# A change to a kernel

A Trainium2 kernel in raw Bass. Each change is traced through the code before it is run; then its result is given, and at the end why.

## The inputs

The reference program's inputs, by name, type and shape:

~~~text
x: float32 [16, 64, 128, 128]
L0_conv_bias: float32 [1, 64, 1, 1]
L0_conv_up_filter: float32 [12, 12]
L0_conv_dn_filter: float32 [12, 12]
L1_conv_ln1_w: float32 [1, 64, 1, 1]
L1_conv_ln1_b: float32 [1, 64, 1, 1]
L1_conv_pw1_w: float32 [128, 64]
L1_conv_pw1_b: float32 [128]
L1_conv_dw_w: float32 [128, 1, 3, 3]
L1_conv_dw_b: float32 [128]
L1_conv_sca_w: float32 [64, 64]
L1_conv_sca_b: float32 [64]
L1_conv_pw2_w: float32 [64, 64]
L1_conv_pw2_b: float32 [64]
L1_conv_ln2_w: float32 [1, 64, 1, 1]
L1_conv_ln2_b: float32 [1, 64, 1, 1]
L1_conv_pw3_w: float32 [128, 64]
L1_conv_pw3_b: float32 [128]
L1_conv_pw4_w: float32 [64, 64]
L1_conv_pw4_b: float32 [64]
L1_conv_beta1: float32 [1, 64, 1, 1]
L1_conv_beta2: float32 [1, 64, 1, 1]
~~~

## The kernel

This version passes the check below. Parts that the changes do not touch are left out, as marked.

~~~python
from contextlib import ExitStack
import concourse.bass as bass
from concourse import mybir
F32 = mybir.dt.float32
F32R = mybir.dt.float32r
I32 = mybir.dt.int32
ALU = mybir.AluOpType
ACT = mybir.ActivationFunctionType
AX = mybir.AxisListType
P = 128
UP = 2 * P
TAPS = 12
# ... lines 13 to 19 left out
def build(nc, x, bias, up_filter, dn_filter, ln1_w, ln1_b, pw1_w, pw1_b, dw_w, dw_b, sca_w, sca_b,
          pw2_w, pw2_b, ln2_w, ln2_b, pw3_w, pw3_b, pw4_w, pw4_b, beta1, beta2, out):
    B, C, H, W = x.shape
# ... lines 23 to 26 left out
    HALF = HW // 2
    CHUNK_ROWS = 16
    CHUNKS = H // CHUNK_ROWS
    BLOCK_ROWS = 4
    BLOCKS = CHUNK_ROWS // BLOCK_ROWS
    N = BLOCK_ROWS * W
    TAIL = HALF // N
    l0_out = nc.dram_tensor("l0_out", [IMGS, H, W], F32, kind="Internal").ap()
    x_rows = x.rearrange("b c h w -> h (b c) w")
    l0_rows = l0_out.rearrange("n h w -> h n w")
    l0_half = l0_out.rearrange("n (s r) w -> s n (r w)", s=2)
    out_half = out.rearrange("b c (s r) w -> s (b c) (r w)", s=2)
    with ExitStack() as ctx:
        def sb(name, shape, dt=F32):
            return ctx.enter_context(nc.sbuf_tensor(name, shape, dt))
        def sem(name):
            return ctx.enter_context(nc.semaphore(name))
        bank = [ctx.enter_context(nc.psum_tensor(f"bank{i}", [P, 512], F32)) for i in range(8)]
# ... lines 45 to 48 left out
        factor = sb("factor", [P, 4, TAPS + 2])
        pairs = sb("pairs", [P, 4, PAIRS])
        fits = sb("fits", [P, 4])
# ... lines 52 to 65 stand in the diff
            for d in dims.values():
                n *= d
            at = used.get(id(home), 0)
            used[id(home)] = at + n
            assert at + n <= home.shape[-1]
            return home[:, at:at + n].rearrange(pattern, **dims)
        res_home = res[:, :]
        split_home = split[:, :, :, :].rearrange("p s r w -> p (s r w)")
        paired_home = paired[:, :, :, :].rearrange("p s r w -> p (s r w)")
        raw = work(res_home, "p (s m w) -> p s m w", s=2, m=4, w=W)
        biased = work(res_home, "p (s m w) -> p s m w", s=2, m=4, w=W)
# ... lines 77 to 84 left out
        band2 = gate[:, 0:PAIRS * 2 * UP].rearrange("p (s o) -> p s o", s=PAIRS)
        used.clear()
        PADW = W + 6
        raw2 = work(res_home, "p (s m w) -> p s m w", s=2, m=4, w=W)
        x_pad = work(res_home, "p (s m w) -> p s m w", s=2, m=4, w=PADW)
        z_pad = work(res_home, "p (s q r m w) -> p s q r m w", s=2, q=2, r=2, m=4, w=PADW)
        y2 = work(res_home, "p (s m w) -> p s m w", s=2, m=4, w=W)
        rawc = sb("rawc", [P, 2, CHUNK_ROWS + 2, W])
        masked2 = rawc[:, :, :, :].rearrange("p s r w -> p (s r w)")[:, 0:PAIRS * UP].rearrange(
# ... lines 94 to 106 stand in the diff
        diag_of = sb("diag_of", [P, P], I32)
        part_of = sb("part_of", [P, P], I32)
        w_nat = sb("w_nat", [P, 5, 2, C])
        w_tap = sb("w_tap", [P, 2, C])
# ... lines 111 to 115 left out
        edge_top = sb("edge_top", [P, W])
        edge_bottom = sb("edge_bottom", [P, W])
        wbd2 = sb("wbd2", [P, P])
        wbd2_b = sb("wbd2_b", [P, P])
        wbd3 = sb("wbd3", [P, 2, P])
# ... lines 121 to 126 stand in the diff
        stats1 = sb("stats1", [P, TAIL, 6])
        stats2 = sb("stats2", [P, TAIL, 6])
        mv = sb("mv", [P, 2])
# ... lines 130 to 133 left out
        gsum = sb("gsum", [P, CHUNKS * BLOCKS // 2])
# ... lines 135 to 172 left out
        g_stored = [sem(f"g_stored{i}") for i in range(2)]
        pe_prep = sem("pe_prep")
        w1_ready = sem("w1_ready")
# ... lines 176 to 182 stand in the diff
        split_done = sem("split_done")
        conv_done = sem("conv_done")
        tgate_ready = sem("tgate_ready")
        gate_done = sem("gate_done")
        bn1_done = sem("bn1_done")
# ... lines 188 to 194 left out
        ln1_ready = sem("ln1_ready")
        ln2_ready = sem("ln2_ready")
        gtot_ready = sem("gtot_ready")
# ... lines 198 to 203 stand in the diff
        b3_done = sem("b3_done")
        w3_ready = sem("w3_ready")
        u2_done = sem("u2_done")
        u1_done = sem("u1_done")
        tgate2_ready = sem("tgate2_ready")
        gate2_ready = sem("gate2_ready")
        pw4_done = sem("pw4_done")
        sum_ready = sem("sum_ready")
        outb_ready = sem("outb_ready")
        out_stored = [sem(f"out_stored{i}") for i in range(2)]
# ... lines 214 to 240 left out
        def each_batch(eng, batch):
            batch(0, True, False, B > 1)
            if B > 2:
                batch(1, True, True, True)
            if B > 3:
                with eng.Fori(0, B - 3) as i:
                    batch(i + 2, True, True, True)
            if B > 1:
                batch(B - 1, True, True, False)
            batch(B, False, True, False)
        SLOTS = CHUNKS * BLOCKS
        PW2_AT = 1
# ... lines 253 to 259 stand in the diff
        def _(sp):
            for f, src in enumerate((up_filter, dn_filter)):
                sp.dma_start(filt[:, f, :, :].rearrange("p a b -> p (a b)"),
                             src.rearrange("a b -> (a b)").partition_broadcast(P)).then_inc(filt_landed, 16)
            sp.dma_start(bias_bc[:, 0, :],
                         bias.rearrange("a c h w -> (a c h w)").partition_broadcast(P)).then_inc(filt_landed, 16)
            def load(u, slot, wait):
                if wait:
                    sp.wait_ge(x_biased, u - 1)
                sp.dma_start(raw[:, slot, :, :], x_rows[:, bass.ds(u * 4, 4), :]).then_inc(x_landed[slot], 16)
            def store(u, slot):
                sp.wait_ge(y_ready, u * 2 + 2)
                sp.dma_start(l0_rows[:, bass.ds(u * 4, 4), :], y[:, slot, :, :]).then_inc(y_stored[slot], 16)
            def separable():
# ... lines 274 to 284 left out
                for slot in range(2):
                    sp.wait_ge(y_stored[slot], 16 * (UNITS // 2))
            def general():
                def unit(u, slot, now, before):
                    if now:
                        if not (isinstance(u, int) and u < 2):
                            sp.wait_ge(g_biased, u - 1)
                        sp.dma_start(raw2[:, slot, :, :], x_rows[:, bass.ds(u * 4, 4), :]
                                     ).then_inc(g_landed[slot], 16)
                    if before:
                        sp.wait_ge(g_y_ready, u)
                        sp.dma_start(l0_rows[:, bass.ds(u * 4 - 4, 4), :], y2[:, 1 - slot, :, :]
                                     ).then_inc(g_stored[1 - slot], 16)
                each_unit(sp, unit, True)
                for slot in range(2):
                    sp.wait_ge(g_stored[slot], 16 * (UNITS // 2))
            by_rank(sp, separable, general)
# ... lines 302 to 318 stand in the diff
                row = 0 if c == 0 else c * CHUNK_ROWS - 1
                for s in range(2):
                    sp.dma_start(rawc[64 * s:64 * s + 64, slot, lo:lo + n, :],
                                 l0_out[bass.ds(b * C, C), row:row + n, :]).then_inc(chunk_landed[slot], 16)
            def load_res(b, q):
                if not (isinstance(b, int) and b == 0):
                    sp.wait_ge(sum_ready, b * TAIL - TAIL + q * 4 + 4)
                    sp.sem_inc(sp_waited, 1)
                for s in range(2):
                    sp.dma_start(res[64 * s:64 * s + 64, q * 4 * N:(q + 1) * 4 * N],
                                 l0_half[s, bass.ds(b * C, C), q * 4 * N:(q + 1) * 4 * N]
# ... lines 330 to 339 stand in the diff
                for c in range(CHUNKS):
                    if conv and c + 2 < CHUNKS:
                        load_chunk(b, c + 2, c % 2)
# ... lines 343 to 363 stand in the diff
                                               (UP + P, P, P + PAD_LO, -2, 1)):
                pool.iota(tap_of[:, lo:lo + n], [[step, n]], base=base,
                          channel_multiplier=per_row).then_inc(tap_index, 1)
# ... lines 367 to 371 left out
            pool.memset(wbd4[:, :], 0.0).then_inc(tap_index, 1)
            pool.wait_ge(filt_landed, 48)
            for b in range(1, B):
                pool.tensor_copy(bias_bc[:, b, :], bias_bc[:, 0, :]).then_inc(bias_spread, 1)
            if B > 1:
                pool.wait_ge(bias_spread, B - 1)
            bias_flat = bias_bc[:, :, :].rearrange("p b c -> p (b c)")
            def separable():
                def unit(u, slot, now, before):
                    pool.wait_ge(x_landed[slot], (u - slot) * 8 + 16)
                    pool.tensor_tensor(biased[:, slot, :, :], raw[:, slot, :, :],
                                       bias_flat[:, bass.ds(u * 4, 4)].unsqueeze(2).to_broadcast([P, 4, W]),
                                       ALU.add).then_inc(x_biased, 1)
                    pool.wait_ge(x_hi_ready, u + 1)
                    pool.tensor_tensor(x_lo[:, slot, :, :], biased[:, slot, :, :], x_hi[:, slot, :, :],
                                       ALU.subtract).then_inc(x_split, 1)
                each_unit(pool, unit, False)
                pool.wait_ge(s4_done, STEPS)
            def general():
# ... lines 391 to 393 left out
                def unit(u, slot, now, before):
                    pool.wait_ge(g_landed[slot], (u - slot) * 8 + 16)
                    if not (isinstance(u, int) and u < 2):
                        pool.wait_ge(g_up_done, u * 4 - 4)
                    pool.tensor_tensor(x_pad[:, slot, :, 3:3 + W], raw2[:, slot, :, :],
                                       bias_flat[:, bass.ds(u * 4, 4)].unsqueeze(2).to_broadcast([P, 4, W]),
                                       ALU.add).then_inc(g_biased, 1)
                each_unit(pool, unit, False)
# ... lines 402 to 407 stand in the diff
                return t[:, a, lo:lo + n]
            def step(g, u, k, live):
                if live[2]:
# ... lines 411 to 414 left out
                    if not (isinstance(h, int) and h < 1):
                        pe.wait_ge(s1_out, h)
                    for m in range(2):
                        for n, (xp, wp) in enumerate(((x_hi, band_lo), (x_hi, band_hi), (x_lo, band_hi))):
# ... lines 419 to 433 left out
                if live[4]:
# ... lines 435 to 438 left out
                    acc = bank[3][:, :].rearrange("p (r m w) -> p r m w", r=2, m=2)
# ... lines 440 to 473 left out
            def general():
                pe.wait_ge(g_bands, 1)
                pe.wait_ge(g_zeroed, 2)
                def unit(u, slot, now, before):
                    if now:
                        pe.wait_ge(g_biased, u + 1)
                        for q in range(2):
                            for h in range(2):
                                acc = bank[2 * q + h]
# ... lines 483 to 485 left out
                                for t in taps:
                                    at = 3 + (t + q - 6) // 2
# ... lines 488 to 491 left out
                    if before:
# ... lines 493 to 496 left out
                        for t in range(PAIRS):
                            q = (t + 1) % 2
                            at = 3 + (t - 5 - q) // 2
                            for h in range(2):
                                mm = nc.tensor.matmul(bank[4][:, :], band2[:, t, UP + h * P:UP + (h + 1) * P],
                                                      z_pad[:, 1 - slot, q, h, :, at:at + W],
# ... lines 503 to 507 left out
            pe.wait_ge(consts_ready, 1)
            pe.wait_ge(pads_zeroed, 2)
            def conv_block(b, i):
# ... lines 511 to 518 stand in the diff
                def window(tile, t):
                    lo = BLOCK_ROWS * j + t // 3
                    return tile[:, slot, lo:lo + BLOCK_ROWS, t % 3:t % 3 + W]
                for t in range(3):
                    nc.tensor.matmul(acc[:, :], w_lo_pair[:, t, :], window(paired, t), start=(t == 0),
                                     stop=False, skip_group_check=True)
                    nc.tensor.matmul(acc[:, :], w_lo_last[:, t, :], window(paired, 6 + t), start=False,
                                     stop=False, skip_group_check=True)
                nc.tensor.matmul(acc[:, :].rearrange("p (r w) -> p r w", w=W)[:, :, 0:W:W - 1],
# ... lines 528 to 532 left out
                if i == SLOTS - 1:
                    nc.tensor.matmul(acc[:, N - W:N], corr[:, :], edge_bottom[:, :],
                                     start=False, stop=False, skip_group_check=True)
                for t in range(9):
                    mm = nc.tensor.matmul(acc[:, :], w_hi[:, t, :], window(split, t), start=False,
                                          stop=(t == 8), skip_group_check=True)
                mm.then_inc(conv_done, 1)
            def swap_stats(n):
                pe.wait_ge(mv_ready, n + 1)
# ... lines 542 to 572 stand in the diff
                        swap_stats(ln2_index(b))
                    if tail and i == FFN_AT:
                        pe.wait_ge(ln2_ready, b)
                        for o in range(2):
                            mm = nc.tensor.matmul(bank[7][:, 8 + o:9 + o], wbd3[:, o, :], ln2ab[:, 1:2],
                                                  start=True, stop=True)
                        mm.then_inc(b3_done, 1)
                    if nxt and i == LN1_AT + 2:
                        swap_stats(b * 2 + 1)
                    if conv:
                        conv_block(b, i)
                    if tail and i == 0:
                        pe.wait_ge(gtot_ready, b)
                        nc.tensor.matmul(bank[7][:, 4:5], wsca[:, :], gtot[:, :], start=True,
# ... lines 587 to 598 stand in the diff
        def _(act):
            def col_load(n, src, lo=0):
                for s in range(2):
                    act.dma_start(col[64 * s:64 * s + 64, n:n + 1], src[lo:lo + C, :]).then_inc(const_landed, 16)
# ... lines 603 to 620 left out
            def step(g, u, k, live):
                if live[0] and k % 2 == 0:
# ... lines 623 to 625 left out
                    nc.scalar.activation(x_hi[:, k // 2, :, :], biased[:, k // 2, :, :],
                                         ACT.Copy).then_inc(x_hi_ready, 1)
                if live[2]:
# ... lines 629 to 632 left out
                    nc.scalar.activation(s1_hi[:, par, :, :].rearrange("p m u -> p (m u)"), bank[0][:, :],
                                         ACT.Copy).then_inc(s1_hi_ready, 1)
                if live[3]:
                    h, par = g - 3, (k - 3) % 2
                    for c in range(2):
# ... lines 638 to 640 left out
                        nc.scalar.activation(z[:, par, c, :, :].rearrange("p m u -> p (m u)"),
                                             bank[1 + c][:, :], ACT.Copy, scale=SLOPE).then_inc(z_scaled, 1)
                if live[4]:
# ... lines 644 to 647 left out
                    nc.scalar.activation(s3_hi[:, par, :, :].rearrange("p r n -> p (r n)"), bank[3][:, :],
                                         ACT.Copy).then_inc(s3_hi_ready, 1)
            def general():
                act.wait_ge(g_zeroed, 2)
                def unit(u, slot, now, before):
                    for n in range(4):
                        q, h = n // 2, n % 2
                        act.wait_ge(g_up_done, u * 4 + n + 1)
                        if n == 0 and not (isinstance(u, int) and u < 2):
                            act.wait_ge(g_down_done, u - 1)
                        nc.scalar.activation(z_pad[:, slot, q, h, :, 3:3 + W],
                                             bank[n][:, :].rearrange("p (m w) -> p m w", w=W),
                                             ACT.Copy, scale=SLOPE).then_inc(g_scaled, 1)
                each_unit(act, unit, False)
            by_rank(act, lambda: each_step(act, step, 6), general)
# ... lines 663 to 679 stand in the diff
                if not (isinstance(b, int) and b == 0 and i < 2):
                    act.wait_ge(gate_done, n - 1)
                nc.scalar.activation(t_gate[:, i % 2, :], bank[i % 3][C:P, :], ACT.Identity,
                                     bias=col_o[C:P, 2:3]).then_inc(tgate_ready, 1)
# ... lines 684 to 689 stand in the diff
                    act.wait_ge(u2_done, n + 1)
                    if not (isinstance(b, int) and b == 0 and j < 2):
                        act.wait_ge(gate2_ready, n - 1)
                    nc.scalar.activation(t_gate2[:, j % 2, :], bank[5][:, :], ACT.Identity,
# ... lines 694 to 709 stand in the diff
                        act.wait_ge(sca_done, b)
                        nc.scalar.activation(attn[:, :], bank[7][:, 4:5], ACT.Sigmoid,
# ... lines 712 to 718 stand in the diff
                    if nxt and i == LN1_AT + 2:
                        act.wait_ge(ln1_ready, b + 2)
                        norm_chunk(b + 1, 0)
            each_batch(act, batch)
        @block.vector
        def _(dve):
            made = [0]
            def prep(ins):
                made[0] += 1
                ins.then_inc(dve_prep, 1)
                dve.wait_ge(dve_prep, made[0])
# ... lines 730 to 803 left out
            for t in range(9):
                dve.wait_ge(pe_prep, t + 1)
                prep(nc.vector.tensor_copy(w_hi[:, t, :], bank[5][:, 0:P]))
                lanes = slice(C, P) if t // 3 == 1 else slice(0, C)
                low = w_lo_last if t // 3 == 2 else w_lo_pair
                nc.vector.tensor_tensor(low[lanes, t % 3, :], bank[5][lanes, 0:P], w_hi[lanes, t, :],
                                        ALU.subtract).then_inc(w1_ready, 1)
            dve.wait_ge(pe_prep, 10)
            prep(nc.vector.tensor_copy(corr[:, :], bank[6][:, 0:P]))
            for s in range(2):
                lanes, own = slice(64 * s, 64 * s + 64), slice(64 * s, 64 * s + 64)
                for o in range(2):
                    prep(nc.vector.tensor_copy(wbd3[lanes, o, own], bank[6][lanes, P + C * o:P + C * o + C]))
# ... lines 817 to 822 stand in the diff
                                                op0=ALU.mult, op1=ALU.add))
            dve.sem_inc(consts_ready, 1)
            def step(g, u, k, live):
                if live[2]:
                    h, par = g - 2, k % 2
                    dve.wait_ge(s1_hi_ready, h + 1)
                    nc.vector.tensor_tensor(s1_lo[:, par, :, :].rearrange("p m u -> p (m u)"), bank[0][:, :],
                                            s1_hi[:, par, :, :].rearrange("p m u -> p (m u)"),
                                            ALU.subtract).then_inc(s1_out, 1)
# ... lines 832 to 837 left out
                if live[4]:
                    h, par = g - 4, k % 2
                    dve.wait_ge(s3_hi_ready, h + 1)
                    nc.vector.tensor_tensor(s3_lo[:, par, :, :].rearrange("p r n -> p (r n)"), bank[3][:, :],
                                            s3_hi[:, par, :, :].rearrange("p r n -> p (r n)"),
                                            ALU.subtract).then_inc(s3_out, 1)
                if live[5]:
# ... lines 845 to 849 left out
                    nc.vector.tensor_copy(y[:, slot, pos:pos + 2, :].rearrange("p m w -> p (m w)"),
                                          bank[4][:, 0:2 * W]).then_inc(y_ready, 1)
# ... lines 852 to 895 left out
            def norm_coefs(n, w, b_, ab, ready):
# ... lines 897 to 903 left out
                link(nc.vector.tensor_tensor(lnt[:, 0:2], mv[:, :], bank[7][:, 0:2], ALU.add))
                link(nc.vector.tensor_tensor(lnt[:, 2:3], mv[:, 0:1], bank[7][:, 0:1], ALU.subtract))
                link(nc.vector.tensor_scalar(lnt[:, 2:3], lnt[:, 2:3], lnt[:, 2:3], 0.25, ALU.mult, ALU.mult))
                link(nc.vector.tensor_scalar(lnt[:, 1:2], lnt[:, 1:2], 0.5, LN_EPS, ALU.mult, ALU.add))
                nc.vector.tensor_tensor(lnt[:, 3:4], lnt[:, 1:2], lnt[:, 2:3], ALU.add).then_inc(var_ready, 1)
                dve.wait_ge(std_ready, n + 1)
                link(nc.vector.reciprocal(lnt[:, 5:6], lnt[:, 4:5]))
                link(nc.vector.tensor_tensor(ab[:, 0:1], lnt[:, 5:6], col[:, w:w + 1], ALU.mult))
                link(nc.vector.tensor_scalar(lnt[:, 6:7], lnt[:, 0:1], -0.5, None, ALU.mult))
                link(nc.vector.tensor_tensor(lnt[:, 6:7], lnt[:, 6:7], ab[:, 0:1], ALU.mult))
# ... lines 914 to 923 stand in the diff
                lo, hi = (1 if c == 0 else 0), CHUNK_ROWS + (1 if c == CHUNKS - 1 else 2)
                if not (isinstance(b, int) and b == 0 and c < 2):
                    dve.wait_ge(conv_done, (q - 1) * BLOCKS)
                if c == 0:
                    nc.vector.memset(split[:, slot, 0, :].bitcast(F32), 0.0)
                    nc.vector.memset(paired[0:C, slot, 0, :].bitcast(F32), 0.0)
                if c == CHUNKS - 1:
                    nc.vector.memset(split[:, slot, CHUNK_ROWS + 1, :].bitcast(F32), 0.0)
                    nc.vector.memset(paired[0:C, slot, CHUNK_ROWS + 1, :].bitcast(F32), 0.0)
# ... lines 933 to 948 stand in the diff
                    in1=t_gate[:, i % 2, :], op0=ALU.add, op1=ALU.mult,
                    accum_out=gsum[lanes, at:at + 1]).then_inc(gate_done, 1)
            def pw2_pair(b, j0):
                for j in (j0, j0 + 1):
                    n = b * TAIL + j
                    dve.wait_ge(pw2_done, n + 1)
                    if j % 4 == 0:
                        dve.wait_ge(res_landed[j // 4], b * 32 + 32)
                    xb = res[:, j * N:(j + 1) * N]
                    nc.vector.scalar_tensor_tensor(out=xb, in0=bank[3 + j % 2][:, :],
                                                   scalar=col[:, BETA1:BETA1 + 1], in1=xb,
                                                   op0=ALU.mult, op1=ALU.add).then_inc(x2_ready, 1)
                for j in (j0, j0 + 1):
                    dve.wait_ge(x2_ready, b * TAIL + j + 1)
# ... lines 963 to 986 stand in the diff
            halves_stats(0, stats1)
            norm_coefs(0, LN1W, LN1B, ln1ab, ln1_ready)
            dve.wait_ge(pads_zeroed, 2)
            split_chunk(0, 0)
            def batch(b, conv, tail, nxt):
# ... lines 992 to 1001 stand in the diff
                        bn1(b + 1, i - BN1_AT)
                    if tail and PW2_AT <= i < LN2_AT:
                        pw2_pair(b - 1, 2 * (i - PW2_AT))
                    if tail and i == LN2_AT:
                        dve.wait_ge(bn2_done, b * TAIL)
                        halves_stats(ln2_index(b), stats2)
                    if tail and i == LN2_AT + 1:
                        norm_coefs(ln2_index(b), LN2W, LN2B, ln2ab, ln2_ready)
                    if tail and i == LN2_AT + 2:
                        for o in range(2):
                            nc.vector.tensor_scalar(wbd3_b[:, o, :], wbd3[:, o, :], ln2ab[:, 0:1], None, ALU.mult)
# ... lines 1013 to 1028 stand in the diff
            each_batch(dve, batch)
NAMES = ["x", "L0_conv_bias", "L0_conv_up_filter", "L0_conv_dn_filter", "L1_conv_ln1_w", "L1_conv_ln1_b",
         "L1_conv_pw1_w", "L1_conv_pw1_b", "L1_conv_dw_w", "L1_conv_dw_b", "L1_conv_sca_w", "L1_conv_sca_b",
# ... lines 1032 to 1048 left out
~~~

## The check

Each version is built for the chip and then run in the instruction-level simulator with its race detector on. The run must end, and the outputs must be finite and agree with the reference within bounds. A version can fail by a data race, a semaphore race, a deadlock, NaN or inf, wrong values, a read of memory that it has not written, or a refusal by the build. The simulator fills memory that was never written with NaN and refuses most reads of bytes that still belong to an earlier tile.

## Change 1, to the kernel above

~~~diff
--- before.py
+++ after.py
@@ -52,14 +52,17 @@
         is_rank1 = sb("is_rank1", [P, 1], I32)
         BAND = 2 * UP
         tap_of = sb("tap_of", [P, BAND], I32)
-        band = sb("band", [P, 2, BAND])
-        band_hi = sb("band_hi", [P, 2, BAND], F32R)
-        band_lo = sb("band_lo", [P, 2, BAND], F32R)
         res = sb("res", [P, HALF])
         gate = sb("gate", [P, HALF])
         split = sb("split", [P, 2, CHUNK_ROWS + 2, W + 2], F32R)
         paired = sb("paired", [P, 2, CHUNK_ROWS + 2, W + 2], F32R)
         masked = gate[:, 0:PAIRS * BAND].rearrange("p (t o) -> p t o", t=PAIRS)
+        t_out = sb("t_out", [P, 2, 2, N])
+        part = sb("part", [P, 4, 2, N], F32R)
+        band = t_out[:, :, :, :].rearrange("p a b n -> p (a b n)")[:, 0:2 * BAND].rearrange(
+            "p (a o) -> p a o", a=2)
+        band_hi, band_lo = (part[:, s, :, :].rearrange("p h n -> p (h n)").rearrange("p (a o) -> p a o", a=2)
+                            for s in range(2))
         used = {}
         def work(home, pattern, **dims):
             n = 1
@@ -94,13 +97,12 @@
             "p (t o) -> p t o", t=PAIRS)
         bias_bc = rawc[:, :, :, :].rearrange("p s r w -> p (s r w)")[:, PAIRS * UP:PAIRS * UP + IMGS].rearrange(
             "p (b c) -> p b c", b=B)
-        stage = sb("stage", [P, 2, 4 * N])
+        stage = sb("stage", [P, 2, 2 * N])
         w_hi = sb("w_hi", [P, 9, P], F32R)
         w_lo_pair = sb("w_lo_pair", [P, 3, P], F32R)
         w_lo_last = sb("w_lo_last", [P, 3, P], F32R)
         t_gate = sb("t_gate", [C, 2, N])
         t_gate2 = sb("t_gate2", [P, 2, N])
-        t_out = sb("t_out", [P, 2, 4, N])
         gate2 = sb("gate2", [P, 2, N])
         ident = sb("ident", [P, P])
         swap = sb("swap", [P, P])
@@ -121,6 +123,9 @@
         wbd3_b = sb("wbd3_b", [P, 2, P])
         wbd4 = sb("wbd4", [P, P])
         wsca = sb("wsca", [P, P])
+        w2_part = sb("w2_part", [P, 2, P], F32R)
+        w3_part = sb("w3_part", [P, 2, 2, P], F32R)
+        w4_part = sb("w4_part", [P, 2, P], F32R)
         col = sb("col", [P, 16])
         LN1W, LN1B, SCAB, PW2B, LN2W, LN2B, PW3B1, PW3B2, PW4B, BETA1, BETA2, OUTB = range(12)
         col_o = sb("col_o", [P, 4])
@@ -176,7 +181,8 @@
         res_landed = [sem(f"res_landed{i}") for i in range(4)]
         stage_landed = [sem(f"stage_landed{i}") for i in range(2)]
         pads_zeroed = sem("pads_zeroed")
-        pair_done = sem("pair_done")
+        pair_top = sem("pair_top")
+        pair_bottom = sem("pair_bottom")
         chunk_landed = [sem(f"chunk_landed{i}") for i in range(2)]
         chunk_normed = sem("chunk_normed")
         split_hi = sem("split_hi")
@@ -198,6 +204,12 @@
         sca_done = sem("sca_done")
         attn_ready = sem("attn_ready")
         w2_ready = sem("w2_ready")
+        gate_hi_ready = sem("gate_hi_ready")
+        gate_parts = sem("gate_parts")
+        x2_hi_ready = sem("x2_hi_ready")
+        x2_parts = sem("x2_parts")
+        gate2_hi_ready = sem("gate2_hi_ready")
+        gate2_parts = sem("gate2_parts")
         pw2_done = sem("pw2_done")
         x2_ready = sem("x2_ready")
         bn2_done = sem("bn2_done")
@@ -253,7 +265,9 @@
         LN2_AT = PW2_AT + TAIL // 2
         FFN_AT = LN2_AT + 3
         BN1_AT = BLOCKS
-        LN1_AT = SLOTS - 4
+        LN1_AT = SLOTS - 8
+        SPLIT_AT = SLOTS - BLOCKS
+        PIECES = ((0, 6), (6, 12), (12, CHUNK_ROWS + 2))
         def ln2_index(b):
             return 2 * b if not (isinstance(b, int) and b == B) else 2 * B - 1
         @block.sync
@@ -302,17 +316,18 @@
             def load_stage(b, q):
                 slot = q % 2
                 if not (isinstance(b, int) and b == 0 and q < 2):
-                    sp.wait_ge(bn1_done, b * TAIL + q * 4 - 4)
+                    sp.wait_ge(bn1_done, b * TAIL + q * 2 - 2)
                     sp.sem_inc(sp_waited, 1)
                 for s in range(2):
                     sp.dma_start(stage[64 * s:64 * s + 64, slot, :],
-                                 l0_half[s, bass.ds(b * C, C), q * 4 * N:(q + 1) * 4 * N]
+                                 l0_half[s, bass.ds(b * C, C), q * 2 * N:(q + 1) * 2 * N]
                                  ).then_inc(stage_landed[slot], 16)
             def load_chunk(b, c, slot, wait=True):
                 q = b * CHUNKS + c
                 if wait:
-                    sp.wait_ge(split_done, q - 1)
-                    sp.wait_ge(pair_done, q - 1)
+                    sp.wait_ge(split_done, (q - 1) * len(PIECES))
+                    sp.wait_ge(pair_top, q - 1)
+                    sp.wait_ge(pair_bottom, q - 1)
                     sp.sem_inc(sp_waited, 1)
                 lo = 1 if c == 0 else 0
                 n = CHUNK_ROWS + 2 - lo - (1 if c == CHUNKS - 1 else 0)
@@ -330,10 +345,10 @@
                                  ).then_inc(res_landed[q], 16)
             def store_out(b, q):
                 slot = q % 2
-                sp.wait_ge(outb_ready, b * TAIL + q * 4 + 4)
+                sp.wait_ge(outb_ready, b * TAIL + q * 2 + 2)
                 sp.sem_inc(sp_waited, 1)
                 for s in range(2):
-                    sp.dma_start(out_half[s, bass.ds(b * C, C), q * 4 * N:(q + 1) * 4 * N],
+                    sp.dma_start(out_half[s, bass.ds(b * C, C), q * 2 * N:(q + 1) * 2 * N],
                                  t_out[64 * s:64 * s + 64, slot, :, :].rearrange("p a n -> p (a n)")
                                  ).then_inc(out_stored[slot], 16)
             def batch(b, conv, tail, nxt):
@@ -343,21 +358,23 @@
                     elif nxt and c + 2 >= CHUNKS:
                         load_chunk(b + 1, c + 2 - CHUNKS, c % 2)
                     if nxt and c < 4:
-                        load_stage(b + 1, c)
+                        load_stage(b + 1, 2 * c)
+                        load_stage(b + 1, 2 * c + 1)
                     if c >= 4:
                         if tail:
-                            store_out(b - 1, c - 4)
+                            store_out(b - 1, 2 * (c - 4))
+                            store_out(b - 1, 2 * (c - 4) + 1)
                         if conv:
                             load_res(b, c - 4)
             load_stage(0, 0)
             load_stage(0, 1)
             load_chunk(0, 0, 0, False)
             load_chunk(0, 1, 1, False)
-            load_stage(0, 2)
-            load_stage(0, 3)
+            for q in range(2, TAIL // 2):
+                load_stage(0, q)
             each_batch(sp, batch)
             for slot in range(2):
-                sp.wait_ge(out_stored[slot], 32 * B * (TAIL // 8))
+                sp.wait_ge(out_stored[slot], 32 * B * (TAIL // 4))
         @block.gpsimd
         def _(pool):
             for lo, n, base, step, per_row in ((0, UP, PAD_LO + 1, -1, 2), (UP, P, PAD_LO, -2, 1),
@@ -402,6 +419,43 @@
             by_rank(pool, separable, general)
             pool.memset(split[:, :, :, :].bitcast(F32), 0.0).then_inc(pads_zeroed, 1)
             pool.memset(paired[:, :, :, :].bitcast(F32), 0.0).then_inc(pads_zeroed, 1)
+            pool.wait_ge(pads_zeroed, 2)
+            def split_lo(b, c, piece):
+                slot, q = c % 2, b * CHUNKS + c
+                lo, hi = PIECES[piece]
+                if c == 0:
+                    lo = max(lo, 1)
+                if c == CHUNKS - 1:
+                    hi = min(hi, CHUNK_ROWS + 1)
+                if piece == 0:
+                    pool.wait_ge(split_hi, q + 1)
+                pool.tensor_tensor(split[C:P, slot, lo:hi, 1:W + 1], rawc[C:P, slot, lo:hi, :],
+                                   split[C:P, slot, lo:hi, 1:W + 1], ALU.subtract).then_inc(split_done, 1)
+                pool.wait_ge(split_done, q * len(PIECES) + piece + 1)
+            def tail_lo(source, hi_ready, n, slot, done):
+                pool.wait_ge(hi_ready, n + 1)
+                pool.tensor_tensor(part[:, slot, 1, :], source, part[:, slot, 0, :],
+                                   ALU.subtract).then_inc(done, 1)
+                pool.wait_ge(done, n + 1)
+            for piece in range(len(PIECES)):
+                split_lo(0, 0, piece)
+            def batch(b, conv, tail, nxt):
+                for i in range(SLOTS):
+                    if tail and i < TAIL // 2:
+                        for j in (2 * i, 2 * i + 1):
+                            tail_lo(gate[:, j * N:(j + 1) * N], gate_hi_ready, (b - 1) * TAIL + j, j % 4,
+                                    gate_parts)
+                    j = i - FFN_AT
+                    if tail and 0 <= j + 1 < TAIL:
+                        tail_lo(res[:, (j + 1) * N:(j + 2) * N], x2_hi_ready, (b - 1) * TAIL + j + 1,
+                                (j + 1) % 2, x2_parts)
+                    if conv and i % BLOCKS < len(PIECES) and i < SLOTS - BLOCKS:
+                        split_lo(b, i // BLOCKS + 1, i % BLOCKS)
+                    if nxt and 0 <= i - SPLIT_AT < len(PIECES):
+                        split_lo(b + 1, 0, i - SPLIT_AT)
+                    if tail and 0 <= j < TAIL:
+                        tail_lo(gate2[:, j % 2, :], gate2_hi_ready, (b - 1) * TAIL + j, 2 + j % 2, gate2_parts)
+            each_batch(pool, batch)
         @block.tensor
         def _(pe):
             def parts(t, a, lo, n):
@@ -511,8 +565,9 @@
                 c, j = i // BLOCKS, i % BLOCKS
                 slot, q, n = c % 2, b * CHUNKS + c, b * SLOTS + i
                 if j == 0:
-                    pe.wait_ge(split_done, q + 1)
-                    pe.wait_ge(pair_done, q + 1)
+                    pe.wait_ge(split_done, (q + 1) * len(PIECES))
+                    pe.wait_ge(pair_top, q + 1)
+                    pe.wait_ge(pair_bottom, q + 1)
                 if not (isinstance(b, int) and b == 0 and i < 3):
                     pe.wait_ge(gate_done, n - (1, 1, 4)[i] if i < 3 else n - 2)
                 acc = bank[i % 3]
@@ -542,31 +597,32 @@
                 nc.tensor.matmul(bank[7][:, 0:2], swap[:, :], mv[:, :], start=True,
                                  stop=True).then_inc(mv_swapped, 1)
             swap_stats(0)
+            def three_terms(acc, w, data):
+                nc.tensor.matmul(acc[:, :], w[:, 1, :], data[:, 0, :], start=True, stop=False)
+                nc.tensor.matmul(acc[:, :], w[:, 0, :], data[:, 0, :], start=False, stop=False)
+                return nc.tensor.matmul(acc[:, :], w[:, 0, :], data[:, 1, :], start=False, stop=True)
             def pw2_block(b, j):
                 if j >= 2:
                     pe.wait_ge(x2_ready, b * TAIL + j - 1)
                 elif not (isinstance(b, int) and b == 0):
                     pe.wait_ge(sum_ready, b * TAIL - 1 + j)
-                nc.tensor.matmul(bank[3 + j % 2][:, :], wbd2_b[:, :], gate[:, j * N:(j + 1) * N],
-                                 start=True, stop=True).then_inc(pw2_done, 1)
+                pe.wait_ge(gate_parts, b * TAIL + j + 1)
+                three_terms(bank[3 + j % 2], w2_part, part[:, j % 4, :, :]).then_inc(pw2_done, 1)
             def ffn_block(b, j):
                 n = b * TAIL + j
+                if j >= 2:
+                    pe.wait_ge(gate2_parts, n - 1)
+                    if j >= 4:
+                        pe.wait_ge(sum_ready, n - 3)
+                    three_terms(bank[3 + j % 2], w4_part, part[:, 2 + j % 2, :, :]).then_inc(pw4_done, 1)
                 if j < TAIL:
-                    x2 = res[:, j * N:(j + 1) * N]
+                    pe.wait_ge(x2_parts, n + 1)
                     if not (isinstance(b, int) and b == 0 and j < 1):
                         pe.wait_ge(tgate2_ready, n)
-                    nc.tensor.matmul(bank[5][:, :], wbd3_b[:, 1, :], x2, start=True,
-                                     stop=True).then_inc(u2_done, 1)
+                    three_terms(bank[5], w3_part[:, :, 1, :], part[:, j % 2, :, :]).then_inc(u2_done, 1)
                     if not (isinstance(b, int) and b == 0 and j < 1):
                         pe.wait_ge(gate2_ready, n)
-                    nc.tensor.matmul(bank[6][:, :], wbd3_b[:, 0, :], x2, start=True,
-                                     stop=True).then_inc(u1_done, 1)
-                if j >= 1:
-                    pe.wait_ge(gate2_ready, n)
-                    if j >= 3:
-                        pe.wait_ge(sum_ready, n - 2)
-                    nc.tensor.matmul(bank[3 + (j - 1) % 2][:, :], wbd4[:, :], gate2[:, (j - 1) % 2, :],
-                                     start=True, stop=True).then_inc(pw4_done, 1)
+                    three_terms(bank[6], w3_part[:, :, 0, :], part[:, j % 2, :, :]).then_inc(u1_done, 1)
             def batch(b, conv, tail, nxt):
                 for i in range(SLOTS):
                     if tail and i == LN2_AT + 2:
@@ -587,12 +643,12 @@
                                          stop=True).then_inc(sca_done, 1)
                     if tail and PW2_AT <= i < LN2_AT:
                         if i == PW2_AT:
-                            pe.wait_ge(w2_ready, b)
+                            pe.wait_ge(w2_ready, 3 * b)
                         for j in range(2):
                             pw2_block(b - 1, 2 * (i - PW2_AT) + j)
-                    if tail and FFN_AT <= i <= FFN_AT + TAIL:
+                    if tail and FFN_AT <= i < FFN_AT + TAIL + 2:
                         if i == FFN_AT:
-                            pe.wait_ge(w3_ready, b)
+                            pe.wait_ge(w3_ready, 3 * b)
                         ffn_block(b - 1, i - FFN_AT)
             each_batch(pe, batch)
         @block.scalar
@@ -663,17 +719,20 @@
             act.wait_ge(consts_ready, 1)
             act.wait_ge(pads_zeroed, 2)
             def norm_chunk(b, c):
-                slot, q = c % 2, b * CHUNKS + c
+                slot = c % 2
                 lo, hi = (1 if c == 0 else 0), CHUNK_ROWS + (1 if c == CHUNKS - 1 else 2)
                 act.wait_ge(chunk_landed[slot], b * (16 * CHUNKS) + (c - slot) * 16 + 32)
                 flat = rawc[:, slot, lo:hi, :].rearrange("p r w -> p (r w)")
                 nc.scalar.activation(flat, flat, ACT.Identity, bias=ln1ab[:, 1:2],
                                      scale=ln1ab[:, 0:1]).then_inc(chunk_normed, 1)
+            def pair_chunk(b, c):
+                slot, q = c % 2, b * CHUNKS + c
+                lo, hi = (1 if c == 0 else 0), CHUNK_ROWS + (1 if c == CHUNKS - 1 else 2)
                 act.wait_ge(chunk_normed, q + 1)
                 if not (isinstance(b, int) and b == 0 and c < 2):
                     act.wait_ge(conv_done, (q - 1) * BLOCKS)
                 nc.scalar.activation(paired[0:C, slot, lo:hi, 1:W + 1], rawc[0:C, slot, lo:hi, :],
-                                     ACT.Copy).then_inc(pair_done, 1)
+                                     ACT.Copy).then_inc(pair_top, 1)
             def gate_block(b, i):
                 n = b * SLOTS + i
                 act.wait_ge(conv_done, n + 1)
@@ -684,6 +743,17 @@
             def sqrt_var(n):
                 act.wait_ge(var_ready, n + 1)
                 nc.scalar.activation(lnt[:, 4:5], lnt[:, 3:4], ACT.Sqrt).then_inc(std_ready, 1)
+            def gate_hi(b, j):
+                if j >= 4:
+                    act.wait_ge(pw2_done, b * TAIL + j - 3)
+                nc.scalar.activation(part[:, j % 4, 0, :], gate[:, j * N:(j + 1) * N],
+                                     ACT.Copy).then_inc(gate_hi_ready, 1)
+            def x2_hi(b, j):
+                act.wait_ge(x2_ready, b * TAIL + (TAIL if j < 2 else j + 1))
+                if j >= 2:
+                    act.wait_ge(u1_done, b * TAIL + j - 1)
+                nc.scalar.activation(part[:, j % 2, 0, :], res[:, j * N:(j + 1) * N],
+                                     ACT.Copy).then_inc(x2_hi_ready, 1)
             def ffn_block(b, j):
                 n = b * TAIL + j
                 if j < TAIL:
@@ -694,16 +764,33 @@
                                          bias=bias3[:, 1:2]).then_inc(tgate2_ready, 1)
                 if j >= 2:
                     act.wait_ge(sum_ready, n - 1)
-                    o = t_out[:, (j - 2) // 4 % 2, (j - 2) % 4, :]
+                    o = t_out[:, (j - 2) // 2 % 2, (j - 2) % 2, :]
                     nc.scalar.activation(o, o, ACT.Identity,
                                          bias=col[:, OUTB:OUTB + 1]).then_inc(outb_ready, 1)
+                if j < TAIL:
+                    act.wait_ge(gate2_ready, n + 1)
+                    if j >= 2:
+                        act.wait_ge(pw4_done, n - 1)
+                    nc.scalar.activation(part[:, 2 + j % 2, 0, :], gate2[:, j % 2, :],
+                                         ACT.Copy).then_inc(gate2_hi_ready, 1)
             sqrt_var(0)
             act.wait_ge(ln1_ready, 1)
             norm_chunk(0, 0)
+            pair_chunk(0, 0)
             def batch(b, conv, tail, nxt):
                 for i in range(SLOTS):
+                    if tail and i == 0:
+                        act.wait_ge(gate_done, b * SLOTS)
+                    if tail and i < TAIL // 2:
+                        for j in range(2):
+                            gate_hi(b - 1, 2 * i + j)
+                    if tail and 0 <= i - FFN_AT + 1 < TAIL:
+                        x2_hi(b - 1, i - FFN_AT + 1)
                     if conv and i % BLOCKS == 0 and i < SLOTS - BLOCKS:
                         norm_chunk(b, i // BLOCKS + 1)
+                        pair_chunk(b, i // BLOCKS + 1)
+                    if nxt and i == SPLIT_AT:
+                        pair_chunk(b + 1, 0)
                     if conv:
                         gate_block(b, i)
                     if tail and i == 0:
@@ -712,7 +799,7 @@
                                              bias=col[:, SCAB:SCAB + 1]).then_inc(attn_ready, 1)
                     if tail and i == LN2_AT + 1:
                         sqrt_var(ln2_index(b))
-                    if tail and FFN_AT <= i <= FFN_AT + TAIL + 1:
+                    if tail and FFN_AT <= i < FFN_AT + TAIL + 2:
                         ffn_block(b - 1, i - FFN_AT)
                     if nxt and i == LN1_AT + 1:
                         sqrt_var(b * 2 + 1)
@@ -817,6 +904,8 @@
                 prep(nc.vector.tensor_copy(wbd2[lanes, own], bank[6][lanes, 2 * P:2 * P + C]))
                 prep(nc.vector.tensor_copy(wbd4[lanes, own], bank[6][lanes, 2 * P + C:3 * P]))
                 prep(nc.vector.tensor_scalar(wsca[:, own], bank[6][:, 3 * P:3 * P + C], 1.0 / HW, None, ALU.mult))
+            prep(nc.vector.tensor_copy(w4_part[:, 0, :], wbd4[:, :]))
+            prep(nc.vector.tensor_tensor(w4_part[:, 1, :], wbd4[:, :], w4_part[:, 0, :], ALU.subtract))
             prep(nc.vector.tensor_tensor(colsum[:, 1:2], col[:, PW2B:PW2B + 1], col[:, BETA1:BETA1 + 1], ALU.mult))
             prep(nc.vector.scalar_tensor_tensor(out=col[:, OUTB:OUTB + 1], in0=col[:, PW4B:PW4B + 1],
                                                 scalar=col[:, BETA2:BETA2 + 1], in1=colsum[:, 1:2],
@@ -914,10 +1003,10 @@
                 link(nc.vector.tensor_tensor(ab[:, 1:2], lnt[:, 6:7], col[:, b_:b_ + 1], ALU.add))
                 dve.sem_inc(ready, 1)
             def bn1(b, j):
-                slot = j // 4 % 2
-                if j % 4 == 0:
-                    dve.wait_ge(stage_landed[slot], b * 64 + (j // 8 + 1) * 32)
-                nc.vector.bn_stats(stats1[:, j, :], stage[:, slot, j % 4 * N:(j % 4 + 1) * N]
+                slot = j // 2 % 2
+                if j % 2 == 0:
+                    dve.wait_ge(stage_landed[slot], b * (8 * TAIL) + (j // 4 + 1) * 32)
+                nc.vector.bn_stats(stats1[:, j, :], stage[:, slot, j % 2 * N:(j % 2 + 1) * N]
                                    ).then_inc(bn1_done, 1)
             def split_chunk(b, c):
                 slot, q = c % 2, b * CHUNKS + c
@@ -933,16 +1022,14 @@
                     nc.vector.memset(paired[C:P, slot, CHUNK_ROWS, :].bitcast(F32), 0.0)
                 dve.wait_ge(chunk_normed, q + 1)
                 nc.vector.tensor_copy(split[:, slot, lo:hi, 1:W + 1], rawc[:, slot, lo:hi, :]).then_inc(split_hi, 1)
-                nc.vector.tensor_copy(paired[C:P, slot, 0:hi - 1, 1:W + 1], rawc[C:P, slot, 1:hi, :])
-                dve.wait_ge(split_hi, q + 1)
-                nc.vector.tensor_tensor(split[C:P, slot, lo:hi, 1:W + 1], rawc[C:P, slot, lo:hi, :],
-                                        split[C:P, slot, lo:hi, 1:W + 1], ALU.subtract).then_inc(split_done, 1)
+                nc.vector.tensor_copy(paired[C:P, slot, 0:hi - 1, 1:W + 1],
+                                      rawc[C:P, slot, 1:hi, :]).then_inc(pair_bottom, 1)
             def gate_block(b, i, tail):
                 n = b * SLOTS + i
                 half, at = i // TAIL, i % TAIL
                 dve.wait_ge(tgate_ready, n + 1)
                 if tail and half == 0:
-                    dve.wait_ge(pw2_done, (b - 1) * TAIL + at + 1)
+                    dve.wait_ge(gate_parts, (b - 1) * TAIL + at + 1)
                 lanes = slice(64 * half, 64 * half + 64)
                 nc.vector.scalar_tensor_tensor(
                     out=gate[lanes, at * N:(at + 1) * N], in0=bank[i % 3][0:C, :], scalar=col_o[0:C, 2:3],
@@ -963,24 +1050,24 @@
                     nc.vector.bn_stats(stats2[:, j, :], res[:, j * N:(j + 1) * N]).then_inc(bn2_done, 1)
             def ffn_block(b, j):
                 n = b * TAIL + j
+                if j >= 2:
+                    dve.wait_ge(pw4_done, n - 1)
+                    o, slot = j - 2, (j - 2) // 2 % 2
+                    if o % 2 == 0 and not (isinstance(b, int) and b == 0 and o < 4):
+                        dve.wait_ge(out_stored[slot], b * (8 * TAIL) + o // 4 * 32)
+                    nc.vector.scalar_tensor_tensor(out=t_out[:, slot, o % 2, :],
+                                                   in0=bank[3 + j % 2][:, :],
+                                                   scalar=col[:, BETA2:BETA2 + 1],
+                                                   in1=res[:, o * N:(o + 1) * N],
+                                                   op0=ALU.mult, op1=ALU.add).then_inc(sum_ready, 1)
                 if j < TAIL:
                     dve.wait_ge(tgate2_ready, n + 1)
                     dve.wait_ge(u1_done, n + 1)
                     if not (isinstance(b, int) and b == 0 and j < 2):
-                        dve.wait_ge(pw4_done, n - 1)
+                        dve.wait_ge(gate2_parts, n - 1)
                     nc.vector.scalar_tensor_tensor(out=gate2[:, j % 2, :], in0=bank[6][:, :],
                                                    scalar=bias3[:, 0:1], in1=t_gate2[:, j % 2, :],
                                                    op0=ALU.add, op1=ALU.mult).then_inc(gate2_ready, 1)
-                if j >= 1:
-                    dve.wait_ge(pw4_done, n)
-                    slot = (j - 1) // 4 % 2
-                    if (j - 1) % 4 == 0 and not (isinstance(b, int) and b == 0 and j - 1 < 8):
-                        dve.wait_ge(out_stored[slot], b * (32 * (TAIL // 8)) + (j - 1) // 8 * 32)
-                    nc.vector.scalar_tensor_tensor(out=t_out[:, slot, (j - 1) % 4, :],
-                                                   in0=bank[3 + (j - 1) % 2][:, :],
-                                                   scalar=col[:, BETA2:BETA2 + 1],
-                                                   in1=res[:, (j - 1) * N:j * N],
-                                                   op0=ALU.mult, op1=ALU.add).then_inc(sum_ready, 1)
             for j in range(TAIL):
                 bn1(0, j)
             dve.wait_ge(bn1_done, TAIL)
@@ -992,10 +1079,17 @@
                 for i in range(SLOTS):
                     if conv and i % BLOCKS == 0 and i < SLOTS - BLOCKS:
                         split_chunk(b, i // BLOCKS + 1)
+                    if nxt and i == SPLIT_AT:
+                        split_chunk(b + 1, 0)
                     if tail and i == 0:
                         dve.wait_ge(attn_ready, b)
                         nc.vector.tensor_scalar(wbd2_b[:, :], wbd2[:, :], attn[:, :], None,
                                                 ALU.mult).then_inc(w2_ready, 1)
+                        dve.wait_ge(w2_ready, 3 * b - 2)
+                        nc.vector.tensor_copy(w2_part[:, 0, :], wbd2_b[:, :]).then_inc(w2_ready, 1)
+                        dve.wait_ge(w2_ready, 3 * b - 1)
+                        nc.vector.tensor_tensor(w2_part[:, 1, :], wbd2_b[:, :], w2_part[:, 0, :],
+                                                ALU.subtract).then_inc(w2_ready, 1)
                     if conv:
                         gate_block(b, i, tail)
                     if nxt and BN1_AT <= i < BN1_AT + TAIL:
@@ -1013,16 +1107,18 @@
                         dve.wait_ge(b3_done, b)
                         nc.vector.tensor_tensor(bias3[:, :], bank[7][:, 8:10], col[:, PW3B1:PW3B2 + 1],
                                                 ALU.add).then_inc(w3_ready, 1)
-                        dve.wait_ge(w3_ready, b)
-                    if tail and FFN_AT <= i <= FFN_AT + TAIL:
+                        dve.wait_ge(w3_ready, 3 * b - 2)
+                        nc.vector.tensor_copy(w3_part[:, 0, :, :], wbd3_b[:, :, :]).then_inc(w3_ready, 1)
+                        dve.wait_ge(w3_ready, 3 * b - 1)
+                        nc.vector.tensor_tensor(w3_part[:, 1, :, :], wbd3_b[:, :, :], w3_part[:, 0, :, :],
+                                                ALU.subtract).then_inc(w3_ready, 1)
+                    if tail and FFN_AT <= i < FFN_AT + TAIL + 2:
                         ffn_block(b - 1, i - FFN_AT)
                     if nxt and i == LN1_AT:
                         dve.wait_ge(bn1_done, (b + 2) * TAIL)
                         halves_stats(b * 2 + 1, stats1)
                     if nxt and i == LN1_AT + 1:
                         norm_coefs(b * 2 + 1, LN1W, LN1B, ln1ab, ln1_ready)
-                    if nxt and i == LN1_AT + 2:
-                        split_chunk(b + 1, 0)
                 if conv:
                     dve.wait_ge(gate_done, (b + 1) * SLOTS)
                     nc.vector.tensor_reduce(gtot[:, :], gsum[:, :], AX.X, ALU.add).then_inc(gtot_ready, 1)
~~~

### Trace

1. Inventory, in diff order.
   - `band` moves onto `t_out`. `band_hi` and `band_lo` move onto the new `part` [P,4,2,N]. `stage` and `t_out` are halved.
   - New `w2_part`, `w3_part`, `w4_part`.
   - `pair_done` splits into `pair_top` and `pair_bottom`. Six new semaphores appear.
   - `LN1_AT` moves; `SPLIT_AT` and `PIECES` are new.
   - SP: stage loads and output stores in halves; new `split_done` counts.
   - Pool: new `split_lo`, `tail_lo` and batch loop.
   - PE: `three_terms`; ffn block reordered by one slot.
   - ACT: `pair_chunk`, `gate_hi`, `x2_hi`, a gate2 copy.
   - DVE: weight splits, reduced `split_chunk`, reordered `ffn_block`.

2. Sizes. With 128 rows of 128 columns and C=64: HALF=8192, N=512, TAIL=16, CHUNKS=8, SLOTS=32. So LN2_AT=9, FFN_AT=12, LN1_AT=24, SPLIT_AT=28. SBUF bytes per partition: -12288 (bands), -8192 (stage), -8192 (t_out), +16384 (part), +4096 (weights) = -8192. `band` needs 1024 of the 2048 elements of `t_out`; `part[:, s]` holds exactly 1024. Space shrinks.

3. Can tail writes meet band readers? The first ACT write to `part` is `gate_hi` in batch 1, after `act.wait_ge(gate_done, b * SLOTS)`. Those gates follow convolutions, which follow PE's L0 matmuls in queue order. DVE writes `t_out` later still. Closed.

4. Stage ring. Load q waits for `bn1_done >= b*16 + 2q - 2`; slot q%2 was last read by j=2q-4 and 2q-3, giving that count. At b=1, q=0 it is 14, covering j=12,13. Four loads of 32 per slot and batch give 128 = `8 * TAIL`, and j//4+1 selects the right load. Only one load per slot is in flight.

5. Does SP's longer wait list starve chunks? At c=1, load_stage(.,3) needs bn1 j=3, at i=7; chunk 4, loaded at c=2, is wanted at i=12. At c=2 the last wait is met at i=11; chunk 5 is wanted at 16. At c=3 it is i=15; chunk 6 is wanted at 20. At c=4 the waits (outb 4, sum 4) are met at i=17; chunk 7 is wanted at 24. At c=5 outb 8 is met at i=21, and chunk (b+1,0) is wanted at 26. No cycle.

6. Output ring. DVE at o=4 waits for `out_stored[0] >= 32`, supplied by store q=0 from o=0,1. At o=12 it waits for 96, supplied by q=4, which needs outb 10. Per slot and batch there are 4*32=128, matching `8 * TAIL`; the end waits for 32*B*4. The in-place ACT add waits for `sum_ready` j-1, and the store waits for ACT.

7. Chunk splitting. ACT writes `paired[0:C]`, DVE writes `paired[C:P]`, and Pool rewrites `split[C:P]` after `split_hi`. PE waits for (q+1)*3, `pair_top` and `pair_bottom`. The DVE pad memsets precede `pair_bottom` in its FIFO. Rows 0-6, 6-12 and 12-18, clipped to 1 or 17 at the ends, cover what DVE copied. Reload of rawc waits for all three consumers. Pool's operands are in SBUF, and each core stays on its own partitions.

8. Does the earlier LN1 overwrite `ln1ab` while chunk 7 uses it? ACT normalises chunk 7 at i=24. DVE at i=24 runs `split_chunk(b, 7)`, which waits for `chunk_normed` b*8+8, before `norm_coefs` at i=25. Closed. bn1 ends at i=19. PE swaps at the start of i=26; its i=25 work needs gate2 j=12, gate2_parts through j=11 and sums through o=9, all issued by DVE or Pool before DVE stops in `norm_coefs`. ACT's `sqrt_var` at i=25 follows gate2 j=13, which DVE issues earlier in i=25. No deadlock. Chunk (b+1,0) is split at i=28, after conv 27, as its count b*32+28 asks.

9. Gate parts. ACT writes j=0..3 into slots 0..3, free because its previous ffn j=17 waited for all sums, hence all pw4. For j=4 it waits for `pw2_done` 1, which PE issues at i=1; j=14,15 at i=7 need 11,12, issued at i=6. DVE overwrites gate column `at` only after `gate_parts` at+1, which proves both the ACT and Pool reads. For half 1, all 16 counts have already passed. PE's pw2 needs `w2_ready` 3b. DVE's own waits 3b-2 and 3b-1 follow its first and second increments, so every weight part is complete.

10. FFN parts. `x2_hi` for j<2 waits for all 16 x2, which implies pw2 finished with slots 0 and 1. For j=2 it waits for `u1_done` 1, the last reader of slot 0. Slots 2 and 3 are protected by `pw4_done` j-1, proving item j-2 consumed. `gate2` reuse waits for `gate2_parts` j-1, and ACT's read precedes Pool's through `gate2_hi_ready`.

11. FFN cycle test at i=14, j=2. PE pw4 for item 0 needs `gate2_parts` 1 from Pool at i=12. PE u2 needs x2_parts 3, from Pool at i=13 after `x2_hi(2)`, which needs u1 of j=0. DVE sums item 0, then waits for tgate2 and u1. ACT makes tgate2 before waiting for that sum and gate2. At j=16,17 only pw4, sum and bias remain, ending at i=29. Each wait points to work already reachable.

12. PSUM. Item j-2 goes to `bank[3 + j % 2]`, and DVE reads that bank. At j=4 PE waits for sum 1, freeing bank 3. The next tail's pw2 j=0 waits for sum 16b-1, covering item 14 in bank 3; j=1 covers item 15 in bank 4. Banks 5 and 6 keep their tgate2/gate2 waits. Each three-term group starts with `start=True` and no other group is open in its bank.

13. Weights. `w3_part` is read after the bias3 increment. Could `wbd3_b` be stale, having no increment of its own? The later DVE instruction's increment follows it in the strict FIFO, and DVE waits for it before copying. `w3_part` holds [hi/lo][o], so `w3_part[:, :, 1, :]` gives hi and lo for o=1. `three_terms` sums lo·hi, hi·hi and hi·lo, dropping only the tiny lo·lo. `w4_part` is made before `consts_ready`.

14. Forecast. Counts, slots and banks agree at first, middle and last trips. The riskiest new access is ACT's and Pool's reuse of `part` across the pw2 and ffn phases; `act.wait_ge(x2_ready, b * TAIL + (TAIL if j < 2 else j + 1))` closes it. Remaining doubt lies in left-out setup lines and the builder. A pass is expected.

Verdict before the run: it passes the check (chance of passing: 80 in 100).

### Result

The version passed the check.

## Why change 1 passed

A near version failed with a data race:

~~~text
RaceCondition: Serialization hazard (Pool instruction with Q7 core 0 reading SBUF partitions 64-79 then Pool instruction with Q7 core 4 reading SBUF partitions 64-79): the earlier instruction is Pool instruction #570 and engine Pool is only synchronized with Pool instructions through #567 when the current instruction issues; two Q7 cores both reading, or both writing, the same 16 SBUF partitions at the same time can corrupt data and hang the Pool engine (seen on trn2 hardware). Make the Pool engine wait for the earlier instruction's completion before it issues the current one.
Earlier instruction:
[cut]
~~~

From that version to this one:

~~~diff
--- before.py
+++ after.py
@@ -420,4 +420,5 @@
             pool.memset(split[:, :, :, :].bitcast(F32), 0.0).then_inc(pads_zeroed, 1)
             pool.memset(paired[:, :, :, :].bitcast(F32), 0.0).then_inc(pads_zeroed, 1)
+            pool.wait_ge(pads_zeroed, 2)
             def split_lo(b, c, piece):
                 slot, q = c % 2, b * CHUNKS + c
@@ -431,8 +432,10 @@
                 pool.tensor_tensor(split[C:P, slot, lo:hi, 1:W + 1], rawc[C:P, slot, lo:hi, :],
                                    split[C:P, slot, lo:hi, 1:W + 1], ALU.subtract).then_inc(split_done, 1)
+                pool.wait_ge(split_done, q * len(PIECES) + piece + 1)
             def tail_lo(source, hi_ready, n, slot, done):
                 pool.wait_ge(hi_ready, n + 1)
                 pool.tensor_tensor(part[:, slot, 1, :], source, part[:, slot, 0, :],
                                    ALU.subtract).then_inc(done, 1)
+                pool.wait_ge(done, n + 1)
             for piece in range(len(PIECES)):
                 split_lo(0, 0, piece)
~~~

The likeliest break was on the Pool queue. `split_lo` works on `split[C:P, ...]`, starting at partition 64, so core 0 serves partitions 64-79. `tail_lo` works on `part[:, slot, 1, :]`, starting at 0, so core 4 serves them. The message states the deciding rule: two Q7 cores both reading, or both writing, the same 16 partitions at once is a hazard. The Trainium skill's GPSIMD page adds that program order does not hold the cores together.

The near version lacked `pool.wait_ge(split_done, q * len(PIECES) + piece + 1)` and `pool.wait_ge(done, n + 1)`. Its message has core 0 reading 64-79 first, then core 4: likely a `split_lo` followed by a `tail_lo`. At the turn of a batch, the three pieces of `split_lo(b + 1, 0, ...)` come just before the next batch's first `tail_lo`. That one waits on `gate_hi_ready`, behind `act.wait_ge(gate_done, b * SLOTS)`, which rests on the old batch's gates and so on its convolutions. These need the old batch's splits, not those three pieces. Synchronization only through #567 when #570 is the earlier instruction fits this. The first wait closes that order; the second closes `tail_lo` before `split_lo`. The repair also adds `pool.wait_ge(pads_zeroed, 2)` between the two memsets, starting at partition 0, and the first `split_lo`, starting at 64; that pair was already ordered through `split_hi`, which DVE raises behind its own `dve.wait_ge(pads_zeroed, 2)`. The result shows only that the simulator accepts this; no chip run is shown.

The trace in hindsight. Steps 4 to 12 closed the ring, slot and bank counts, and those recount correctly, but the core hazard was not seen. Step 7 is false: "each core stays on its own partitions". In `split_lo` core 0 serves 64-79; in `tail_lo` core 4 does. No step cites the two Pool waits that keep these apart. Step 14 is false in "The riskiest new access is ACT's and Pool's reuse of `part`": the near run broke on a Pool-to-Pool pair that the `x2_ready` line does not order. The pass settles step 14's doubt about left-out lines and the builder for this check. Step 2 rested on H and W of 128 and C of 64, which the input list gives for `x`.

To carry over. When a change adds Pool compute instructions with different start partitions, map each one's Q7 cores from its own start, and check that a completion wait separates neighbours in which different cores serve the same 16 partitions.
